# A change to a kernel

A Trainium2 kernel in raw Bass. Each change is traced through the code before it is run; then its result is given, and at the end why.

## The inputs

From the reference program:

~~~python
kernel_name = 'mk_hybrid_d1_jaxref_r4_53d7ef'
~~~

The reference program's inputs, by name, type and shape:

~~~text
L0_attn_a_X: float32 [2, 2048, 256]
L0_attn_a_ln1_w: float32 [2, 256]
L0_attn_a_ln1_b: float32 [2, 256]
L0_attn_a_ln2_w: float32 [2, 256]
L0_attn_a_ln2_b: float32 [2, 256]
L0_attn_a_WQ: float32 [2, 8, 256, 32]
L0_attn_a_WK: float32 [2, 8, 256, 32]
L0_attn_a_WV: float32 [2, 8, 256, 32]
L0_attn_a_gn_w: float32 [2, 256]
L0_attn_a_gn_b: float32 [2, 256]
L0_attn_a_WG: float32 [2, 256, 256]
L0_attn_a_WO: float32 [2, 256, 256]
L0_attn_a_ffn_w1: float32 [2, 256, 1024]
L0_attn_a_ffn_b1: float32 [2, 1024]
L0_attn_a_ffn_w2: float32 [2, 1024, 256]
L0_attn_a_ffn_b2: float32 [2, 256]
L0_attn_b_Wq: float32 [256, 256]
L0_attn_b_Wk: float32 [64, 256]
L0_attn_b_Wv: float32 [64, 256]
L0_attn_b_Wo: float32 [256, 256]
L0_attn_b_q_gain: float32 [16]
L0_attn_b_pair_mix: float32 [8, 2, 2]
L0_ffn_w_up: float32 [1024, 256]
L0_ffn_w_down: float32 [256, 1024]
~~~

## The kernel

This version passes the check below. Parts that the changes do not touch are left out, as marked.

~~~python
from contextlib import ExitStack
import numpy as np
import concourse.bass as bass
from concourse import mybir
F32 = mybir.dt.float32
F32R = mybir.dt.float32r
BF16 = mybir.dt.bfloat16
ALU = mybir.AluOpType
ACT = mybir.ActivationFunctionType
AX = mybir.AxisListType
P = 128
D = 256
# ... lines 13 to 15 left out
B, S = 2, 2048
L = 2
T = B * S
NT = T // P
TB = 4
NB = NT // TB
BT = TB * P
EPS = 1e-5
def at_least(eng, sem, value):
    if isinstance(value, int) and value <= 0:
        return
    eng.wait_ge(sem, value)
def apart(eng, waited):
    eng.sem_inc(waited, 1)
def skewed(eng, body, n, first=1, last=1):
# ... lines 31 to 39 left out
def live(idx, total):
    return not isinstance(idx, int) or 0 <= idx < total
def high_half(nc, job):
    src, hi, _ = job
    return nc.scalar.activation(hi, src, ACT.Copy)
def low_half(nc, job):
    src, hi, lo = job
# ... lines 47 to 49 left out
def last_block(b):
    return isinstance(b, int) and b == NB
# ... lines 52 to 55 left out
def at_start(idx):
    return isinstance(idx, int) and idx == 0
def ffn(nc, name, X, ident, lane, *, up, down, norm=None, hidden_bias=None, out_bias=None,
# ... lines 59 to 62 left out
    with ExitStack() as c:
        def sb(n, shape, dt=F32):
            return c.enter_context(nc.sbuf_tensor(f"{name}_{n}", shape, dt))
# ... lines 66 to 102 left out
        yp = [[bank(f"yp{k}{s}") for s in range(2)] for k in range(2)]
# ... lines 104 to 139 left out
        y_full = sem("y_full")
# ... lines 141 to 177 left out
        def fresh(b):
            return live(b, TOTAL) and not (ready and at_start(b)) and not done(b - 1)
# ... lines 180 to 227 left out
        def _(pool):
# ... lines 229 to 247 left out
            def window_gain():
# ... lines 249 to 252 left out
                nc.gpsimd.tensor_scalar(gain[:, 0:WH], gain[:, 0:WH], WD ** -0.5, None, ALU.mult).then_inc(gain_set, 1)
            def first_head_scales():
# ... lines 255 to 260 left out
                nc.gpsimd.tensor_tensor(rms[:, 2, :], rms[:, 1, :], window["gain"][:, :], ALU.mult).then_inc(head_scaled, 1)
# ... lines 262 to 275 left out
            def scales(b, k):
# ... lines 277 to 283 left out
                nc.gpsimd.tensor_scalar(work[:, 0, :], mv[:, k, :, 1], EPS, None, ALU.add).then_inc(work_done, 1)
# ... lines 285 to 287 left out
            def squared_scales(b, k):
# ... lines 289 to 292 left out
                nc.gpsimd.tensor_scalar(work[:, 0, :], var, EPS, None, ALU.add).then_inc(work_done, 1)
# ... lines 294 to 301 left out
                nc.gpsimd.tensor_scalar(work[:, 0, :], work[:, 2, :], 1e-8, None, ALU.mult).then_inc(work_done, 1)
# ... lines 303 to 306 left out
            def plain_scale(b, k):
# ... lines 308 to 310 left out
                nc.gpsimd.tensor_scalar(work[:, 0, :], mv[:, k, :, 1], EPS, None, ALU.add).then_inc(work_done, 1)
# ... lines 312 to 325 left out
            def add_squares(b, m):
# ... lines 327 to 329 left out
                nc.gpsimd.tensor_tensor(h_sq[:, m, :], h_sq[:, m, :], h_sq[:, m + 1, :], ALU.add).then_inc(sq_added, 1)
            def rows_rms(b):
# ... lines 332 to 336 left out
                nc.gpsimd.tensor_scalar(rms[:, 1, :], rms[:, 0, :], 1e-8, None, ALU.add).then_inc(rms_work, 1)
# ... lines 338 to 388 left out
        def _(dve):
# ... lines 390 to 431 left out
            def residual(b, k):
# ... lines 433 to 436 left out
                for s in range(2):
                    dve.wait_ge(y_full, 2 * b + s + 1)
# ... lines 439 to 443 left out
                    for t in (2 * s, 2 * s + 1):
                        one = rows(b, t).rearrange("p o d -> p (o d)")
                        nc.vector.scalar_tensor_tensor(out=one, in0=yp[k][s][:, (t % 2) * D:(t % 2 + 1) * D],
                                                       scalar=inv_rms[:, k, t:t + 1], in1=one,
                                                       op0=ALU.mult, op1=ALU.add).then_inc(y_done, 1)
            def centre_values():
                vw = values.rearrange("p k (h d) -> p k h d", h=H)
                dve.wait_ge(prefetched, 16 * len(loads))
                nc.vector.tensor_reduce(v_sums[:, :, :], vw, axis=AX.X, op=ALU.add).then_inc(v_summed, 1)
# ... lines 453 to 465 left out
            def ternary_piece(k):
                j, cols = k // 8, slice(BT * (k // 2 % 4), BT * (k // 2 % 4 + 1))
                src, out = make_ternary[j]
# ... lines 469 to 476 left out
            def mix_weights(step):
                wo, mix, out_hi, out_lo = window["wo"], window["mix"], window["out_hi"], window["out_lo"]
                for a in range(2):
# ... lines 480 to 484 left out
                    if step == 1:
                        dve.wait_ge(mix_first, a + 1)
                        nc.vector.scalar_tensor_tensor(out=mixed[:, 1, a, :], in0=wo[:, 1, :],
                                                       scalar=mix[:, 1, a:a + 1], in1=mixed[:, 0, a, :],
                                                       op0=ALU.mult, op1=ALU.add).then_inc(mix_whole, 1)
# ... lines 490 to 496 left out
            def first_square_sums():
                dve.wait_ge(v_cleared, 1)
                dve.wait_ge(sq_done, 1)
                nc.vector.tensor_reduce(window["sq_sum"][:, :], window["sq"][:, :, :],
                                        axis=AX.X, op=ALU.add).then_inc(sq_sum_done, 1)
# ... lines 502 to 505 left out
            def first_rotate():
                dve.wait_ge(raw_done, 1)
                heads, hd, rot = WH + WKV, WD // 2, window["rot"]
                src = window["raw"][:, 0, 0:heads * WD].rearrange("p (h d) -> p h d", h=heads)
# ... lines 510 to 517 left out
            def first_pad():
                heads, rot = WH + WKV, window["rot"]
                dve.wait_ge(rot_done, 1)
                nc.vector.tensor_tensor(rot[:, 0, :, :], rot[:, 0, :, :], rot[:, 1, :, :], ALU.add).then_inc(rot_sum_done, 1)
# ... lines 522 to 599 left out
        def _(act):
            def hidden(b, m):
                act.wait_ge(h_full, MF * b + m + 1)
                at_least(act, h_ready, MF * b + m - R + 1)
                if m == R - 1:
                    at_least(act, y_full, 2 * b)
                else:
                    at_least(act, h_used, (MF - 1) * (b if m >= R else b - 1) + (m - R) % MF + 1)
                if ternary and m in (1, 3, 7):
                    at_least(act, pool_sq, POOL_SQ * b + (m == 7))
                fn = ACT.Gelu if ternary else ACT.Silu
                bias = 0.0 if ternary else hidden_bias[:, m:m + 1]
                nc.scalar.activation(h[:, m % R, :], hp[m % 2][:, :], fn, bias=bias)
                nc.scalar.activation(h_hi[:, m % R, :], hp[m % 2][:, :], fn, bias=bias).then_inc(h_read, 1)
# ... lines 614 to 643 left out
            def for_next_stage(g, m):
# ... lines 645 to 655 left out
                if g == 2 and m >= 4 and make_ternary:
# ... lines 657 to 661 left out
                    src = make_ternary[j][0][:, 2 * BT * half:2 * BT * (half + 1)]
# ... lines 663 to 689 left out
        def _(pe):
            up_passes = [(xt_hi, w) for w in up] + [(xt_lo, up[0])]
            down_passes = [(h_hi, w) for w in down] + [(h_lo, down[0])]
            def up_product(b, m, k):
                if m == 0:
                    pe.wait_ge(xt_ready, KD * (b + 1))
                at_least(pe, h_read, MF * b + m - 1)
                todo = [(j, x, w) for j in range(KD) for x, w in up_passes]
                for n, (j, x, w) in enumerate(todo):
                    last = nc.tensor.matmul(hp[m % 2][:, :], w[:, j, m * P:(m + 1) * P], x[:, k, j, :],
                                            start=(n == 0), stop=(n == len(todo) - 1))
                last.then_inc(h_full, 1)
            def down_product(b, m, k, between=None):
# ... lines 703 to 705 left out
                for t in range(TB):
# ... lines 707 to 714 left out
                    if m == MF - 1 and t % 2 == 1:
                        last.then_inc(y_full, 1)
# ... lines 717 to 753 left out
            def transpose_sums(b):
                pe.wait_ge(sums_moved, b + 1)
                nc.tensor.transpose(sqp[:, 0:P], sq_sums[:, :], ident[:, :]).then_inc(ms_full, 1)
# ... lines 757 to 772 left out
            def made_before():
                if ready:
                    pe.sem_inc(tp_full, KD * BEGUN)
                if begun:
                    pe.sem_inc(h_full, MF)
                    pe.sem_inc(h_used, MF - 1)
                    pe.sem_inc(y_full, 2)
# ... lines 780 to 810 left out
H, HD = 8, 32
HG = 4
NG = H // HG
CPB = S // BT
def retention_tables():
# ... lines 816 to 823 left out
    cos = np.stack([dup(np.cos(angle) * up), dup(np.cos(angle) / up)], 1)
    sin = np.stack([dup(np.sin(angle) * up), dup(np.sin(angle) / up)], 1)
    sin[..., 0::2] *= -1.0
    rotary = np.stack([cos, sin], 1).reshape(S // P, P, 2, 2, HD).transpose(1, 0, 2, 3, 4)
    gamma = 1.0 - np.exp(np.linspace(np.log(1.0 / 32), np.log(1.0 / 128), H))
    p = np.arange(P, dtype=np.float64)[:, None]
    decay = np.repeat(gamma, HD)[None, :] ** -p
    group_eps = EPS * gamma[None, :] ** (-2.0 * p)
    row = np.arange(P)
    carry = np.stack([dup(vec)[row % HD] * gamma[HG * j + row // HD] ** P for j in range(NG)], 1)
    own = row[:, None] // HD == row[None, :] // HD
    state = carry[:, :, None] * own[:, None, :]
    causal = (row[None, :] >= row[:, None]).astype(np.float64)
    return {k: np.ascontiguousarray(v, np.float32) for k, v in
            dict(rotary=rotary, decay=decay, group_eps=group_eps, carry=carry, state_decay=state,
                 causal=causal).items()}
def retention(nc, name, X, ident, lane, *, qkv, gate, out_w, norm, gn, rotary, decay, group_eps, carry, state_decay,
              causal, next_up, next_down, next_bias, scratch, loads=(), halves=(), next_norm=None, first=None):
    with ExitStack() as c:
        def sb(n, shape, dt=F32):
            return c.enter_context(nc.sbuf_tensor(f"{name}_{n}", shape, dt))
        def sem(n):
            return nc.alloc_semaphore(f"{name}_{n}")
        HT = 2 * P
        if first is not None:
            v_sums = sb("v_weight_sums", [P, KD, H])
            table_set = sb("table_set", [P, 1])
        stats = sb("stats", [P, TB, 6])
        work = sb("scale_work", [P, 2, 2, TB])
# ... lines 853 to 859 stand in the diff
        pr = sb("probs", [P, 2, HG, NG, P])
        state = sb("state", [P, B, 2, NG, P])
        own_state = sb("own_state", [P, B, NG, HD])
        state_in = sb("state_in", [P, NG, HD])
# ... lines 864 to 867 left out
        sums = sb("sums", [P, 2, 2 * H])
        rstd = sb("rstd", [P, 2 * H])
# ... lines 870 to 874 left out
        sc = c.enter_context(nc.psum_tensor(f"{name}_sc", [P, HG, BT], F32))
        yp, kv, back, vp = (sc[:, h, HT:2 * HT] for h in range(HG))
# ... lines 877 to 906 left out
        qk_done = sem("qk_done")
# ... lines 908 to 914 left out
        pr_done = sem("pr_done")
        kv_full = sem("kv_full")
        in_done = sem("in_done")
        state_done = sem("state_done")
        y_full = sem("y_full")
        y_moved = sem("y_moved")
# ... lines 921 to 936 left out
        NH = NT // 2
        AHEAD = 2 * TB
# ... lines 939 to 942 left out
        def rows(i, at, t, n=1):
# ... lines 944 to 946 left out
        def fresh(b):
            return live(b, TOTAL) and not (first is None and at_start(b))
# ... lines 949 to 968 left out
        def _(pool):
            nc.gpsimd.memset(minus_half[:, :], -0.5).then_inc(consts_set, 1)
            nc.gpsimd.memset(state[:, :, :, :, :], 0.0).then_inc(consts_set, 1)
# ... lines 972 to 978 left out
            def scales(b, at):
                pool.wait_ge(mv_done, b + 1)
                at_least(pool, xn_done, b - 1)
                par = at % 2
# ... lines 983 to 985 left out
                nc.gpsimd.tensor_scalar(work[:, 0, kinds - 1, :], var, EPS, None, ALU.add).then_inc(eps_added, 1)
# ... lines 987 to 995 left out
                nc.gpsimd.tensor_tensor(work[:, 1, 0:kinds, :],
                                        mv[:, par, :, 0].unsqueeze(1).to_broadcast([P, kinds, TB]),
                                        scale[:, par, 0, 0:kinds, :], ALU.mult).then_inc(scale_work, 1)
                pool.wait_ge(scale_work, 2 * b + 2)
                apart(pool, pool_waited)
                nc.gpsimd.tensor_scalar(scale[:, par, 1, 0:kinds, :], work[:, 1, 0:kinds, :], -1.0, None, ALU.mult
                                        ).then_inc(scale_done, 1)
            def first_scale(b):
                pool.wait_ge(mv_done, b + 1)
                apart(pool, pool_waited)
                nc.gpsimd.tensor_scalar(work[:, 0, 0, :], mv[:, b, :, 1], 1.0 if first is None else 1.0 + EPS,
                                        EPS if first is None else EPS * EPS, ALU.mult, ALU.add).then_inc(eps_added, 1)
# ... lines 1008 to 1010 left out
            def scale_in_place(b):
                apart(pool, pool_waited)
                nc.gpsimd.tensor_scalar(work[:, 0, 1, :], mv[:, b, :, 1], EPS, None, ALU.add).then_inc(eps_added, 1)
# ... lines 1014 to 1017 left out
                nc.gpsimd.tensor_tensor(work[:, 1, 1, :], mv[:, b, :, 0], scale[:, b, 0, 1, :], ALU.mult
# ... lines 1019 to 1021 left out
                nc.gpsimd.tensor_scalar(scale[:, b, 1, 1, :], work[:, 1, 1, :], -1.0, None, ALU.mult
                                        ).then_inc(scale_done, 1)
            def second_scale():
                kinds = 2 if first is not None else 1
                pool.wait_ge(mv_done, NB + 2)
                pool.wait_ge(scale_work, 2 * NB + 1)
                apart(pool, pool_waited)
                nc.gpsimd.tensor_scalar(work[:, 0, 0, :], mv[:, 1, :, 1], EPS, None, ALU.add).then_inc(eps_added, 1)
                pool.wait_ge(eps_added, kinds * (NB + 1) + 1)
                nc.gpsimd.tensor_tensor(next_scale[:, 1, :], work[:, 0, 0, :], minus_half[:, 0:TB], ALU.pow
# ... lines 1032 to 1040 stand in the diff
                nc.gpsimd.tensor_tensor(rstd[:, :], sums[:, 1, :], minus_half[:, :], ALU.pow).then_inc(rstd_done, 1)
                pool.wait_ge(rstd_done, q + 1)
                groups = y[:, at % 2, :, :].rearrange("p t (h d) -> p (t h) d", h=H)
                nc.gpsimd.tensor_tensor(groups, groups, rstd[:, :].unsqueeze(2).to_broadcast([P, 2 * H, HD]),
                                        ALU.mult).then_inc(yn_done, 1)
            def gated(q, at):
                pool.wait_ge(yt_read, q + 1)
                half = at % 2
                nc.gpsimd.tensor_tensor(yt[:, :, :], yt[:, :, :], gt[:, at // 2 % 2, :, HT * half:HT * (half + 1)],
                                        ALU.mult).then_inc(gy_done, 1)
            def body(i):
                for k in range(U):
                    n = U * i + k - AHEAD
                    if live(n, NT):
                        rotary_sum(n, k)
                    if k % TB == TB - 1 and fresh(2 * i + k // TB):
# ... lines 1057 to 1067 left out
                    at = (k - AHEAD - 4) // 2
                    if k % 2 == 0 and live(4 * i + at, NH):
                        group_rstd(4 * i + at, at)
                    at = (k - AHEAD - 5) // 2
# ... lines 1072 to 1075 left out
        def _(dve):
            def centre_values():
                vw = first["values"].rearrange("p k (h d) -> p k h d", h=H)
                dve.wait_ge(qkv_loaded, 16)
                nc.vector.tensor_reduce(v_sums[:, :, :], vw, axis=AX.X, op=ALU.add).then_inc(v_summed, 1)
                dve.wait_ge(v_summed, 1)
                for j in range(KD):
                    last = nc.vector.scalar_tensor_tensor(
                        out=vw[:, j, :, :], in0=v_sums[:, j, :].unsqueeze(2).to_broadcast([P, H, HD]),
                        scalar=-1.0 / HD, in1=vw[:, j, :, :], op0=ALU.mult, op1=ALU.add)
# ... lines 1086 to 1098 left out
            def statistics(b, i, at, t):
                if t == 0:
                    at_least(dve, mv_done, b)
                if first is not None and not last_block(b) and not after_last(b) and (t == 0 or at_start(b)):
# ... lines 1103 to 1112 left out
            def input_low(b, j, at):
                dve.wait_ge(xt_read, KD * b + j + 1)
                par = at % 2
                nc.vector.tensor_tensor(xt_lo[:, par, j, :], xt[:, j, :], xt_hi[:, par, j, :].bitcast(F32),
# ... lines 1117 to 1128 stand in the diff
                                                   ALU.mult)
                last.then_inc(qk_read, 1)
            def masked(n, at):
# ... lines 1132 to 1137 stand in the diff
                                        causal[:, :].unsqueeze(1).unsqueeze(1).to_broadcast([P, HG, NG, P]),
                                        ALU.mult).then_inc(pr_done, 1)
            def values(n, at):
                dve.wait_ge(v_full, n + 1)
                at_least(dve, y_full, n - 1)
                nc.vector.tensor_tensor(v[:, at % 2, :, :].rearrange("p h d -> p (h d)"), vp, decay[:, :], ALU.mult
                                        ).then_inc(v_done, 1)
            def next_state(n, at):
                t, par = at % TB, at // TB % 2
                dve.wait_ge(kv_full, n + 1)
                at_least(dve, state_done, n if t else n - TB)
                nc.vector.tensor_tensor(state_in[:, :, :], kv[:, 0:NG * HD].rearrange("p (j e) -> p j e", j=NG),
                                        own_state[:, par, :, :], ALU.add).then_inc(in_done, 1)
                dve.wait_ge(in_done, n + 1)
                nc.vector.tensor_tensor(own_state[:, par, :, :], state_in[:, :, :],
                                        carry[:, :].unsqueeze(2).to_broadcast([P, NG, HD]), ALU.mult)
                nc.vector.tensor_tensor(state[:, par, (t + 1) % 2, :, :].rearrange("p j (h e) -> p j h e", h=HG),
                                        state_in[:, :, :].unsqueeze(2).to_broadcast([P, NG, HG, HD]),
                                        state_decay[:, :, :].rearrange("p j (h e) -> p j h e", h=HG), ALU.mult
                                        ).then_inc(state_done, 1)
            def square_sums(q):
                dve.wait_ge(sq_done, q + 1)
                at_least(dve, rstd_done, q)
                nc.vector.tensor_reduce(sums[:, 0, :], y_sq[:, :, :].rearrange("p t (h d) -> p (t h) d", h=H),
                                        axis=AX.X, op=ALU.add).then_inc(sq_sum_done, 1)
                dve.wait_ge(sq_sum_done, q + 1)
                nc.vector.tensor_tensor(sums[:, 1, :].rearrange("p (t h) -> p t h", t=2),
                                        sums[:, 0, :].rearrange("p (t h) -> p t h", t=2),
                                        group_eps[:, :].unsqueeze(1).to_broadcast([P, 2, H]), ALU.add
# ... lines 1167 to 1171 left out
            def residual(q, i, at):
# ... lines 1173 to 1176 left out
                nc.vector.tensor_tensor(x_rows, pj[1][:, :].rearrange("p (t d) -> p t d", t=2), x_rows, ALU.add
                                        ).then_inc(wo_done, 1)
            def first_normalise(b):
# ... lines 1180 to 1182 left out
                for t in range(TB):
                    last = nc.vector.tensor_scalar(xn[:, t, :], X[:, CPB * TB * b + t, :], mv[:, b, t, 0:1],
                                                   scale[:, b, 0, 0, t:t + 1],
                                                   ALU.subtract, ALU.mult)
                last.then_inc(xn_done, 1)
            def next_normalise():
                dve.wait_ge(next_scaled, 1)
                dve.wait_ge(tp_full, KD * (NB + 1))
                for t in range(TB):
                    last = nc.vector.tensor_scalar(xn[:, t, :], X[:, TB + t, :], mv[:, 1, t, 0:1],
                                                   next_scale[:, 1, t:t + 1], ALU.subtract, ALU.mult)
# ... lines 1194 to 1201 left out
                                        ).then_inc(h_ready, 1)
            def next_residual():
                for s in range(2):
                    dve.wait_ge(next_y_full, s + 1)
# ... lines 1206 to 1211 stand in the diff
                hidden_low(0)
                next_normalise()
                residual(NH - 3, i, NH - 3 - 4 * i)
                hidden_low(1)
# ... lines 1216 to 1229 left out
            def body(i):
# ... lines 1231 to 1233 left out
                for k in range(U):
                    n = U * i + k - AHEAD
                    if first is not None and at_start(n):
                        dve.wait_ge(rotary_loaded, 16 * 2)
                    if live(n, NT):
                        rotate(n, i, k - AHEAD)
# ... lines 1240 to 1255 left out
                    if k % 2 == 0:
                        at = (k - AHEAD - 4) // 2
                        if live(4 * i + at, NH):
                            square_sums(4 * i + at)
                        at = (k - AHEAD - 6) // 2
                        if live(4 * i + at, NH):
                            gated_low(4 * i + at)
                    else:
                        at = (k - AHEAD) // TB + 1
                        if fresh(2 * i + at) and not at_start(n - 1):
                            input_low(2 * i + at, k % TB // 2, at)
                        if first is not None and at_start(i) and k == U - 1:
                            own_low(2)
                            own_low(3)
# ... lines 1270 to 1277 stand in the diff
                        if k % TB < TB - 1:
                            statistics(2 * i + k // TB, i, k // TB, k % TB)
                        if k % TB == TB - 2:
                            statistics(2 * i + k // TB, i, k // TB, TB - 1)
# ... lines 1282 to 1299 left out
        def _(act):
# ... lines 1301 to 1308 left out
            def rows_in_place(b, i, at):
                for t in range(TB):
                    row = rows(i, at, t).rearrange("p o d -> p (o d)")
                    last = nc.scalar.activation(row, row, ACT.Identity, bias=scale[:, at % 2, 1, 1, t:t + 1],
                                                scale=scale[:, at % 2, 0, 1, t:t + 1])
                last.then_inc(x_done, 1)
            def own_high(j):
                high_half(nc, first["halves"][j]).then_inc(own_hi_done, 1)
            def inputs(b, j, at):
# ... lines 1318 to 1320 left out
                par = at % 2
# ... lines 1322 to 1335 left out
            def columns_out(n, at):
                act.wait_ge(y_full, n + 1)
                at_least(act, back_full, n - 1)
                nc.scalar.activation(y_cols[:, at % 2, :, :].rearrange("p j n -> p (j n)"), yp, ACT.Copy
                                     ).then_inc(y_moved, 1)
            def rows_out(n, q, at):
                act.wait_ge(back_full, n + 1)
                if at % 2 == 0:
                    at_least(act, yt_full, q - 1)
                nc.scalar.activation(y[:, at // 2 % 2, at % 2, :], back, ACT.Copy).then_inc(y_done, 1)
            def squares(q, at):
                act.wait_ge(y_done, 2 * q + 2)
                at_least(act, sq_sum_done, q)
                nc.scalar.activation(y_sq[:, :, :], y[:, at % 2, :, :], ACT.Square, scale=HD ** -0.5
# ... lines 1350 to 1361 left out
            def hidden(m):
                act.wait_ge(h_full, m + 1)
                at_least(act, h_ready, m - R + 1)
                at_least(act, h_used, m - R + 1)
                bias = next_bias[:, m:m + 1]
                nc.scalar.activation(h[:, m % R, :], hp[m % 2][:, :], ACT.Silu, bias=bias)
                nc.scalar.activation(h_hi[:, m % R, :], hp[m % 2][:, :], ACT.Silu, bias=bias).then_inc(h_read, 1)
            def next_inputs(j):
                act.wait_ge(next_tp_full, j + 1)
                act.wait_ge(xt_ready, KD * NB + j + 1)
                act.wait_ge(v_full, NT)
                for out in (xt[:, j, :], xt_hi[:, 1, j, :]):
                    last = nc.scalar.activation(out, next_tp[j], ACT.Identity,
# ... lines 1375 to 1388 stand in the diff
                hidden(2)
                gated_high(NH - 2)
                hidden(3)
                normed(NH - 1)
                hidden(4)
                gated_high(NH - 1)
                hidden(5)
                next_inputs(0)
                next_inputs(1)
                hidden(6)
                hidden(7)
            def body(i):
                if isinstance(i, int) and i == N + 1:
                    drain()
                    return
# ... lines 1404 to 1411 stand in the diff
                    if live(n - 3, NT):
                        rows_out(n - 3, q, k - AHEAD - 3)
                    if t % 2 == 0:
# ... lines 1415 to 1420 stand in the diff
                        if t == 0 and fresh(b + 1) and not at_start(b) and not at_start(b + 1):
                            normalise(b + 1, i, at + 1)
                            if first is not None and not last_block(b + 1):
                                rows_in_place(b + 1, i, at + 1)
                        if t == 2 and first is not None and at_start(b):
                            act.wait_ge(scale_done, 2)
                            rows_in_place(1, i, at + 1)
                        if live(n, NT):
                            gates(b, t // 2, at)
                    else:
                        if first is not None and at_start(i) and k == TB + 1:
# ... lines 1432 to 1437 stand in the diff
                            act.wait_ge(gate_loaded, 16)
                            own_high(3)
                        half = (k - AHEAD - 5) // 2
                        if live(4 * i + half, NH):
# ... lines 1442 to 1448 left out
                    if at_start(i) and k == U - 1 and first is not None:
                        act.wait_ge(scale_done, 1)
                        rows_in_place(0, i, 0)
# ... lines 1452 to 1469 left out
        def _(pe):
# ... lines 1471 to 1490 left out
            def project_values(n, at):
# ... lines 1492 to 1494 left out
                at_least(pe, pr_done, n - 1)
# ... lines 1496 to 1505 left out
            def transposes(b, j, m):
# ... lines 1507 to 1512 left out
                for t in range(TB):
                    last = nc.tensor.transpose(transposed(b, j)[:, t * P:(t + 1) * P], xn[:, t, j * P:(j + 1) * P],
                                               ident[:, :])
                last.then_inc(tp_full, 1)
            def transpose_heads(n, at):
                pe.wait_ge(qk_done, n + 1)
                at_least(pe, tq_done, n)
                for f in range(2):
                    for j in range(NG):
# ... lines 1522 to 1534 stand in the diff
                        strip = slice(HD * h, HD * (h + 1))
                        last = nc.tensor.matmul(sc[:, h, j * P:(j + 1) * P], qkt[strip, at % 2, 1, j, :],
                                                qkt[strip, at % 2, 0, j, :], start=True, stop=True)
                last.then_inc(sc_full, 1)
            def chunk_out(n, at):
                t, par = at % TB, at // TB % 2
# ... lines 1541 to 1556 stand in the diff
                        last = nc.tensor.matmul(yp[strip, j * P:(j + 1) * P], v[:, at % 2, HG * j + h, :],
                                                pr[:, at % 2, h, j, :], start=False, stop=(j == NG - 1))
                last.then_inc(y_full, 1)
            def transpose_back(n, at):
                pe.wait_ge(y_moved, n + 1)
                at_least(pe, y_done, n)
                if live(n + 1, NT):
                    pe.wait_ge(pr_done, n + 2)
                for j in range(NG):
                    last = nc.tensor.transpose(back[:, j * P:(j + 1) * P], y_cols[:, at % 2, j, :], ident[:, :])
                last.then_inc(back_full, 1)
            def transpose_outputs(q, at):
# ... lines 1569 to 1573 left out
                for j in range(KD):
                    for t in range(2):
                        col = j * HT + t * P
                        last = nc.tensor.transpose(tr[1][:, col:col + P], y[:, at % 2, t, j * P:(j + 1) * P],
                                                   ident[:, :])
# ... lines 1579 to 1594 left out
            def up_product(m):
                if m == 0:
                    pe.wait_ge(xt_ready, KD * (NB + 1))
                    pe.wait_ge(qk_read, NT)
                elif m == 1:
                    pe.wait_ge(tq_done, NT)
                else:
                    pe.wait_ge(h_read, m - 1)
                three(hp[m % 2][:, :], lambda a, j: next_up[a][:, j, m * P:(m + 1) * P], lambda a, j: xs[a][:, 0, j, :]
                      ).then_inc(h_full, 1)
# ... lines 1605 to 1617 left out
            def next_transposes(j):
                pe.wait_ge(next_xn_done, 1)
                if j == 1:
                    pe.wait_ge(y_done, NT)
                for t in range(TB):
                    last = nc.tensor.transpose(next_tp[j][:, t * P:(t + 1) * P], xn[:, t, j * P:(j + 1) * P], ident[:, :])
# ... lines 1624 to 1633 stand in the diff
                up_product(2)
                down_product(0)
                up_product(3)
                out_product(NH - 2)
                down_product(1)
                transpose_outputs(NH - 1, NH - 1)
                up_product(4)
                down_product(2)
                up_product(5)
# ... lines 1643 to 1646 left out
                up_product(6)
                down_product(4)
                up_product(7)
# ... lines 1650 to 1652 left out
            def body(i):
# ... lines 1654 to 1656 left out
                for k in range(U):
                    n, t = U * i + k - AHEAD, k % TB
                    b, at = 2 * i + (k - AHEAD) // TB, (k - AHEAD) // TB
                    if live(n, NT):
                        project_heads(n, b, k - AHEAD)
                    if at_start(n) and first is None:
# ... lines 1663 to 1668 stand in the diff
                        if live(n, NT):
                            gate_product(b, t // 2, 4 * i + (k - AHEAD) // 2, at)
                        if fresh(b + 1) and not at_start(n):
                            transposes(b + 1, t // 2, 4 * i + (k - AHEAD) // 2 + 2)
                    else:
                        half = (k - AHEAD - 7) // 2
                        if live(4 * i + half, NH):
                            out_product(4 * i + half)
                        half = (k - AHEAD - 5) // 2
                        if live(4 * i + half, NH):
# ... lines 1679 to 1686 stand in the diff
                        transpose_back(n - 2, k - 2)
            skewed(pe, body, N, first=2, last=2)
WH, WKV, WD = 16, 4, 16
WIN = 64
# ... lines 1691 to 1694 left out
def window_tables():
# ... lines 1696 to 1698 left out
    cos, sin = np.cos(angle), np.sin(angle)
    tab = np.stack([np.concatenate([cos, cos], 1), np.concatenate([sin, -sin], 1)], 1)
# ... lines 1701 to 1703 left out
    own, before = np.where(m <= n, 0.0, MASKED), np.where(m > n, 0.0, MASKED)
# ... lines 1705 to 1710 left out
def window_attention(nc, name, X, ident, lane, *, qkv, out_w, gain, win_rotary, masks, ident_b, ident_r, minus_half,
                     padded, kt, v_odd, v_even, raw, sq, sq_sum, rms, rot):
    R = 4
    with ExitStack() as c:
        def sb(n, shape, dt=F32):
            return c.enter_context(nc.sbuf_tensor(f"{name}_{n}", shape, dt))
        def sem(n):
            return nc.alloc_semaphore(f"{name}_{n}")
        NH = WH + WKV
# ... lines 1720 to 1739 left out
        sc = c.enter_context(nc.psum_tensor(f"{name}_sc", [P, WKV, BT], F32))
# ... lines 1741 to 1778 left out
        y_full = sem("y_full")
        y_moved = sem("y_moved")
# ... lines 1781 to 1793 left out
        def fresh(n):
            return live(n, NT) and not (isinstance(n, int) and n < TB)
# ... lines 1796 to 1817 left out
        def _(pool):
# ... lines 1819 to 1828 left out
            def next_scales():
# ... lines 1830 to 1832 left out
                nc.gpsimd.tensor_scalar(next_work[:, 0, :], var, EPS, None, ALU.add).then_inc(next_work_done, 1)
# ... lines 1834 to 1847 left out
            def norm_scale(n, k):
# ... lines 1849 to 1851 left out
                nc.gpsimd.tensor_scalar(work[:, :], mv[:, k % 2, 1:2], EPS, None, ALU.add).then_inc(eps_added, 1)
# ... lines 1853 to 1869 left out
            def head_scales(n):
# ... lines 1871 to 1875 left out
                nc.gpsimd.tensor_tensor(rms[:, 2, :], rms[:, 1, :], gain[:, :], ALU.mult).then_inc(rms_done, 1)
# ... lines 1877 to 1902 left out
        def _(dve):
# ... lines 1904 to 1940 left out
            def normalise(n, i, k, lag):
                dve.wait_ge(scale_done, n + 1)
                at_least(dve, tp_full, n - 1)
                par = (k - lag) % 2
# ... lines 1945 to 1951 left out
            def rotate(n, i, k, lag):
# ... lines 1953 to 1955 left out
                src = raw[:, at % 2, 0:NH * WD].rearrange("p (h d) -> p h d", h=NH)
# ... lines 1957 to 1966 left out
            def square_sums(n):
# ... lines 1968 to 1970 left out
                nc.vector.tensor_reduce(head_sums(n)[:, :], sq[:, :, :],
                                        axis=AX.X, op=ALU.add).then_inc(sq_sum_done, 1)
# ... lines 1973 to 1980 left out
            def pad(n, k):
# ... lines 1982 to 1984 left out
                nc.vector.tensor_tensor(
                    padded[:, k % 2, :, :, 0:WD].rearrange("p c g d -> p (c g) d"), rot[:, 0, :, :],
                    rms[:, 2, :].unsqueeze(2).to_broadcast([P, NH, WD]), ALU.mult).then_inc(padded_done, 1)
# ... lines 1988 to 1996 left out
            def divide(n, k):
# ... lines 1998 to 2002 left out
                nc.vector.tensor_tensor(yn[:, :, :].rearrange("p c (e d) -> p (c e) d", d=WD), rows[:, :, 0:WD],
                                        inv[:, k % 2, :].unsqueeze(2).to_broadcast([P, NC * PAIRS * WKV, WD]),
                                        ALU.mult).then_inc(yn_done, 1)
# ... lines 2006 to 2015 left out
            def residual(n, i, k, lag):
                dve.wait_ge(wo_full, C0 + n + 1)
                x_row = X[:, row(i, k, lag), :].rearrange("p o d -> p (o d)")
                nc.vector.tensor_tensor(x_row, pj[:, 0:D], x_row, ALU.add).then_inc(wo_done, 1)
# ... lines 2020 to 2078 left out
        def _(act):
# ... lines 2080 to 2115 left out
            def columns_out(n):
                act.wait_ge(y_full, n + 1)
                at_least(act, back_full, n)
                nc.scalar.activation(y_cols[:, :, :].rearrange("p c n -> p (c n)"), wide[:, :], ACT.Copy
                                     ).then_inc(y_moved, 1)
# ... lines 2121 to 2177 left out
        def _(pe):
# ... lines 2179 to 2215 left out
            def transpose_keys(n, k):
# ... lines 2217 to 2219 left out
                nc.tensor.transpose(tr[:, D:D + P], padded[:, k % 2, 2 * PAIRS, :, :].rearrange("p g d -> p (g d)"),
                                    ident[:, :]).then_inc(tk_full, 1)
# ... lines 2222 to 2266 left out
            def weighted(n, k):
# ... lines 2268 to 2280 left out
                last.then_inc(y_full, 1)
            def transpose_back(n):
                pe.wait_ge(y_moved, n + 1)
                for s in range(NC * PAIRS):
                    last = nc.tensor.transpose(wide[:, s * P:(s + 1) * P], y_cols[:, s, :], ident[:, :])
                last.then_inc(back_full, 1)
# ... lines 2287 to 2363 left out
def hybrid_block(nc, d, out):
    x_blocks = d["x"].rearrange("(b q) d -> b q d", q=BT)
    out_blocks = out.rearrange("(b q) d -> b q d", q=BT)
    with ExitStack() as ctx:
        def sb(n, shape, dt=F32, at=ctx):
            return at.enter_context(nc.sbuf_tensor(n, shape, dt))
# ... lines 2370 to 2375 left out
        kept = {n: sb(f"c_{n}", list(d[n].shape)) for n in ("ident", "ln1", "ln2", "gn", "b1", "b2")}
        ident = kept["ident"]
# ... lines 2378 to 2396 left out
        win_stage, at = {}, 0
        for n in ("win_wqkv", "win_wo", "pair_mix", "q_gain", "win_rotary", "win_masks"):
            src = d[n].rearrange("(k p) n -> p k n", p=P) if n == "win_wqkv" else d[n]
# ... lines 2400 to 2453 left out
        NH = WH + WKV
# ... lines 2455 to 2471 left out
def lay_out(i):
# ... lines 2473 to 2484 left out
    return dict(
# ... lines 2486 to 2498 left out
        ident=np.eye(P, dtype=np.float32),
# ... lines 2500 to 2512 left out
~~~

## The check

Each version is built for the chip and then run in the instruction-level simulator with its race detector on. The run must end, and the outputs must be finite and agree with the reference within bounds. A version can fail by a data race, a semaphore race, a deadlock, NaN or inf, wrong values, a read of memory that it has not written, or a refusal by the build. The simulator fills memory that was never written with NaN and refuses most reads of bytes that still belong to an earlier tile. The race detector takes semaphore waits and drains, with what follows from them, as order. Queue order serves between TensorE's matmuls and transposes, except in the row-tile case below; on another engine it does not order a compute instruction's write after an earlier compute instruction's read, whatever the distance. It also counts as data races, when nothing orders them, two engines on one PSUM bank and 32-partition quadrant, reads included; two matmuls from different row tiles of one tiling mode into one bank and quadrant; and two Pool instructions in which different Q7 cores both read or both write the same 16 partitions, the cores being counted from each operand's start partition. A wait on an engine's compute instruction covers its earlier compute instructions. Most reads of SBUF or PSUM bytes last written under another tensor's name are refused, padding included.

## Change 1, to the kernel above

~~~diff
--- before.py
+++ after.py
@@ -853,7 +853,7 @@
         scale = sb("scale", [P, 2, 2, 2, TB])
         minus_half = sb("minus_half", [P, 2 * H])
         xn, xt, xt_hi, xt_lo, mv, next_scale = lane
-        qk = sb("qk", [P, 2, 2, H, HD])
+        qk = sb("qk", [P, TB, 2, H, HD])
         qk_sin = sb("qk_sin", [P, 2, 2, H, HD])
         v = sb("v", [P, 2, H, HD])
         qkt = sb("qkt", [P, 2, 2, NG, P])
@@ -1032,9 +1032,8 @@
                                         ).then_inc(next_scaled, 1)
             def rotary_sum(n, at):
                 pool.wait_ge(qk_read, n + 1)
-                r = at % 2
-                nc.gpsimd.tensor_tensor(qk[:, r, :, :, :], qk[:, r, :, :, :], qk_sin[:, r, :, :, :], ALU.add
-                                        ).then_inc(qk_done, 1)
+                r, whole_ = at % 2, qk[:, at % TB, :, :, :]
+                nc.gpsimd.tensor_tensor(whole_, whole_, qk_sin[:, r, :, :, :], ALU.add).then_inc(qk_done, 1)
             def group_rstd(q, at):
                 pool.wait_ge(var_done, q + 1)
                 at_least(pool, yn_done, q)
@@ -1117,12 +1116,13 @@
                                         ALU.subtract).then_inc(xt_ready, 1)
             def rotate(n, i, at):
                 dve.wait_ge(qk_full, n + 1)
-                at_least(dve, kv_full, n - 1)
+                at_least(dve, kv_full, n - 3)
+                at_least(dve, qk_done, n - 1)
                 r, t, pair = at % 2, at % TB, i + at // TB // 2
                 src = pj[0][:, :].rearrange("p (a h d) -> p a h d", a=2, h=H)
                 tab = rotary[:, bass.ds(TB * pair + t, 1), :, :, :].rearrange("p o f a d -> p (o f) a d")
                 cos = tab[:, 0, :, :].unsqueeze(2).to_broadcast([P, 2, H, HD])
-                nc.vector.tensor_tensor(qk[:, r, :, :, :], src, cos, ALU.mult)
+                nc.vector.tensor_tensor(qk[:, t, :, :, :], src, cos, ALU.mult)
                 for o in range(2):
                     sin = tab[:, 1, :, o::2].unsqueeze(2).to_broadcast([P, 2, H, HD // 2])
                     last = nc.vector.tensor_tensor(qk_sin[:, r, :, :, o::2], src[:, :, :, 1 - o::2], sin,
@@ -1132,6 +1132,8 @@
                 dve.wait_ge(sc_full, n + 1)
                 if live(n + 1, NT):
                     dve.wait_ge(v_full, n + 2)
+                else:
+                    dve.wait_ge(y_full, n)
                 at_least(dve, y_full, n - 1)
                 nc.vector.tensor_tensor(pr[:, at % 2, :, :, :],
                                         sc[:, :, 0:HT].rearrange("p h (j n) -> p h j n", j=NG),
@@ -1206,6 +1208,7 @@
                     two = X[:, 2 * s:2 * s + 2, :]
                     nc.vector.tensor_tensor(two, next_y[s].rearrange("p (t d) -> p t d", t=2), two, ALU.add)
             def drain(i):
+                next_state(NT - 2, NT - 2)
                 masked(NT - 1, NT - 1)
                 square_sums(NH - 2)
                 gated_low(NH - 3)
@@ -1270,8 +1273,8 @@
                         at = (k - AHEAD - 7) // 2
                         if live(4 * i + at, NH):
                             residual(4 * i + at, i, at)
-                    if live(n - 1, NT):
-                        next_state(n - 1, k - 1)
+                    if live(n - 2, NT):
+                        next_state(n - 2, k - 2)
                     if at_start(i) and k >= TB:
                         pass
                     elif fresh(2 * i + k // TB) or (after_last(2 * i + k // TB) and i == N):
@@ -1375,14 +1378,14 @@
                                                 bias=next_norm[:, 1, j:j + 1], scale=next_norm[:, 0, j:j + 1])
                 last.then_inc(next_xt_read, 1)
             def drain():
-                columns_out(NT - 2, NT - 2)
                 rows_out(NT - 3, NH - 2, NT - 3)
                 squares(NH - 2, NH - 2)
+                columns_out(NT - 2, NT - 2)
                 gated_high(NH - 3)
                 hidden(0)
+                hidden(1)
+                rows_out(NT - 2, NH - 1, NT - 2)
                 columns_out(NT - 1, NT - 1)
-                rows_out(NT - 2, NH - 1, NT - 2)
-                hidden(1)
                 rows_out(NT - 1, NH - 1, NT - 1)
                 squares(NH - 1, NH - 1)
                 normed(NH - 2)
@@ -1404,8 +1407,6 @@
                 for k in range(U):
                     n, t = U * i + k - AHEAD, k % TB
                     b, at = 2 * i + (k - AHEAD) // TB, (k - AHEAD) // TB
-                    if live(n - 2, NT):
-                        columns_out(n - 2, k - 2)
                     if at_start(n - 2):
                         inputs(1, 0, 1)
                     q = 4 * i + (k - AHEAD - 3) // 2
@@ -1415,6 +1416,8 @@
                         half = (k - AHEAD - 4) // 2
                         if live(4 * i + half, NH):
                             squares(4 * i + half, half)
+                        if live(n - 2, NT):
+                            columns_out(n - 2, k - 2)
                         half = (k - AHEAD - 6) // 2
                         if live(4 * i + half, NH):
                             gated_high(4 * i + half)
@@ -1432,6 +1435,8 @@
                             act.wait_ge(early_loaded, 16 * len(first["early"]))
                         if fresh(b + 1) and not at_start(n - 1):
                             inputs(b + 1, t // 2, at + 1)
+                        if live(n - 2, NT):
+                            columns_out(n - 2, k - 2)
                         if first is not None and at_start(i) and k == U - 1:
                             act.wait_ge(v_centred, 1)
                             own_high(2)
@@ -1522,13 +1527,14 @@
                         col = (f * NG + j) * P
                         last = nc.tensor.transpose(
                             tr[0][:, col:col + P],
-                            qk[:, at % 2, f, HG * j:HG * (j + 1), :].rearrange("p h d -> p (h d)"), ident[:, :])
+                            qk[:, at % TB, f, HG * j:HG * (j + 1), :].rearrange("p h d -> p (h d)"), ident[:, :])
                 last.then_inc(tq_full, 1)
             def scores(n, at):
                 pe.wait_ge(tq_done, n + 1)
                 pe.wait_ge(v_done, n + 1)
-                at_least(pe, y_moved, n)
-                at_least(pe, in_done, n)
+                at_least(pe, pr_done, n)
+                at_least(pe, y_moved, n - 1)
+                at_least(pe, in_done, n - 1)
                 at_least(pe, y_done, n - 1)
                 for j in range(NG):
                     for h in range(HG):
@@ -1541,16 +1547,20 @@
                 if at_start(n):
                     pe.wait_ge(consts_set, 3)
                 pe.wait_ge(pr_done, n + 1)
+                at_least(pe, y_moved, n)
+                at_least(pe, in_done, n)
                 for j in range(NG):
                     for h in range(HG):
                         strip = slice(HD * h, HD * (h + 1))
-                        last = nc.tensor.matmul(kv[strip, j * HD:(j + 1) * HD], qk[:, at % 2, 1, HG * j + h, :],
+                        last = nc.tensor.matmul(kv[strip, j * HD:(j + 1) * HD], qk[:, at % TB, 1, HG * j + h, :],
                                                 v[:, at % 2, HG * j + h, :], start=True, stop=True)
                 last.then_inc(kv_full, 1)
                 at_least(pe, state_done, n if t else n - TB)
                 for j in range(NG):
-                    nc.tensor.matmul(yp[:, j * P:(j + 1) * P], state[:, par, t % 2, j, :],
-                                     qkt[:, at % 2, 0, j, :], start=(j == 0), stop=False)
+                    for h in range(HG):
+                        strip = slice(HD * h, HD * (h + 1))
+                        nc.tensor.matmul(yp[strip, j * P:(j + 1) * P], state[:, par, t % 2, j, strip],
+                                         qkt[:, at % 2, 0, j, :], start=(j == 0), stop=False)
                 for j in range(NG):
                     for h in range(HG):
                         strip = slice(HD * h, HD * (h + 1))
@@ -1624,10 +1634,11 @@
                 last.then_inc(next_tp_full, 1)
             def drain():
                 scores(NT - 1, NT - 1)
+                chunk_out(NT - 2, NT - 2)
                 up_product(0)
+                up_product(1)
+                transpose_back(NT - 2, NT - 2)
                 chunk_out(NT - 1, NT - 1)
-                transpose_back(NT - 2, NT - 2)
-                up_product(1)
                 out_product(NH - 3)
                 transpose_back(NT - 1, NT - 1)
                 transpose_outputs(NH - 2, NH - 2)
@@ -1663,6 +1674,8 @@
                         pe.sem_inc(tp_full, KD)
                     if live(n - 1, NT):
                         scores(n - 1, k - 1)
+                    if live(n - 2, NT):
+                        chunk_out(n - 2, k - AHEAD - 2)
                     if live(n, NT):
                         project_values(n, k - AHEAD)
                     if t % 2 == 0:
@@ -1679,8 +1692,6 @@
                             transpose_outputs(4 * i + half, half)
                     if live(n, NT):
                         transpose_heads(n, k)
-                    if live(n - 1, NT):
-                        chunk_out(n - 1, k - AHEAD - 1)
                     if at_start(n - 1):
                         transposes(1, 0, 2)
                     if live(n - 2, NT):
~~~

### Trace

1. Hunks in order.
- `qk` grows from 2 to TB=4 slots, adding 2·2·256·4 = 4096 bytes per partition.
- `rotary_sum` uses `qk` slot `at % TB`, with `qk_sin` still on `at % 2`.
- `rotate` waits `kv_full` n-3 and `qk_done` n-1, and writes slot t.
- `masked` gets an `else` wait on `y_full` n.
- DVE drain gains `next_state(NT - 2)`, and the DVE body calls `next_state(n - 2)`.
- ACT drain and body move `columns_out`.
- `transpose_heads` reads the new slot.
- `scores` waits `pr_done` n, `y_moved` n-1 and `in_done` n-1.
- `chunk_out` waits `y_moved` n and `in_done` n. Its state product is split into four 32-column strips.
- PE drain and body run `chunk_out` one chunk later, after the next `scores`.

2. Banks. `sc` is [P, 4, 512] fp32, 2 KiB per h, so each h is one bank. `yp, kv, back, vp = (sc[:, h, HT:2 * HT] ...)` puts yp in the upper half of bank 0, kv in bank 1, back in bank 2 and vp in bank 3. Scores take the lower half of all four. Anything that touches yp therefore shares bank 0 with the scores of head 0.

3. Slots of `qk`. Does `rotate(8)` overwrite a slot still read? It writes slot 0, last used by chunk 4. `kv_full >= 5` covers `chunk_out(4)`, whose kv products read it. `qk_sin` slot 0 was read by `rotary_sum(6)`; `qk_done >= 7` covers that. First trips n=0..3 have untouched slots. The last, n=31, writes slot 3 after `kv_full >= 28`, which is chunk 27. `AHEAD` is 8, so k and k-AHEAD give the same remainder by 4. Closed.

4. Two-slot buffers under the later `chunk_out`. `values(n)` writes v[n%2], which `chunk_out(n-2)` reads; `y_full >= n-1` is exactly that chunk. `masked(n-1)` writes a `pr` slot read by `chunk_out(n-3)`; its `y_full >= n-2` covers it. `transpose_heads(n)` follows `chunk_out(n-2)` on PE, so a copy into `qkt` that waits on `tq_full` is behind the old reader. The wait lines of that copy are left out. The argument `k - AHEAD - 2` at k=0 is -10: t = 2 and par = 1, the preceding block, as n-2 demands.

5. State product. Strip h of `state` as stationary has K=128, M=32, output `yp[strip]`, quadrant h. Each quadrant gets `start` at j=0, which clears bits in bank 0 × that quadrant. j=1 finds clear bits and overwrites; the v·pr products then add on the same columns. Lower-half data is kept, since the Trainium skill's PSUM page says only bits are cleared. K is 128 throughout these products, so no pair of row tiles arises. The columns outside a strip are not lost, as each strip is computed. Values hold.

6. Deadlock. At PE iteration n: `scores(n-1)` needs `pr_done >= n-1` (`masked(n-2)`), `y_moved >= n-2` and `in_done >= n-2`. `chunk_out(n-2)` needs `y_moved >= n-2` and `in_done >= n-2`, that is `columns_out(n-3)` and `next_state(n-3)`, both from the previous iteration. `project_values(n)` then lets `masked(n-1)` go. In the drain, `masked(31)` needs `y_full >= 31` from `chunk_out(30)`, which needs only `masked(30)` and older work. No cycle shows.

7. TensorE against the readers. Does `chunk_out(n-2)` write bank 0 while DVE reads scores n-1? In the body `masked(n-1)` waits `v_full >= n+1`, and `project_values(n)` is issued after `chunk_out(n-2)`; matmuls complete in order. In the drain the new `dve.wait_ge(y_full, n)` takes that place. `transpose_back(n-2)` waits `pr_done >= n`. PE against DVE is ordered.

8. ACT against DVE on bank 0. Before the change, `scores(n)` waited `y_moved >= n`, so `columns_out(n-1)` had ended before scores n existed, hence before `masked(n)`. Now `scores(n)` waits only `y_moved >= n-1`. The stronger wait moved into `chunk_out(n)`, which itself stands behind `pr_done >= n+1`, so it does nothing for `masked(n)`.

9. Is another order left between `columns_out(30)` and `masked(31)`? NT is 32. PE drain: `scores(31)`, `chunk_out(30)`, `up_product(0)`. `scores(31)` needs `y_moved >= 30`, which is `columns_out(29)`. `chunk_out(30)` raises `y_full` to 31.
- ACT: `columns_out(30)` waits `y_full >= 31` and `back_full >= 29`, then reads `yp`: bank 0, columns 256..511, all four quadrants.
- DVE: `next_state(30)` needs `kv_full >= 31`; `masked(31)` needs `sc_full >= 32`, `y_full >= 31` and `y_full >= 30`, then reads `sc[:, :, 0:HT]`: bank 0, columns 0..255, all quadrants.

Both are released by the same increment. Neither names `y_moved` or `pr_done` of the other.

10. Indirect paths. The preceding ACT work is `rows_out(29)`, with `back_full >= 30`; that `transpose_back(29)` waited `pr_done >= 31`, which is `masked(30)`, not 31. `squares(14)` waits `sq_sum_done >= 14`, an older step. On DVE, `next_state(30)` waits on PE and DVE semaphores only. No path from `columns_out(30)` to `masked(31)`, nor back, is printed. Both functions are whole on the page.

11. Mid-run, n=12: `columns_out(10)` starts at `y_full >= 11`, while `masked(11)` starts at `sc_full >= 12`, `v_full >= 13`. `project_values(12)` prints `pr_done >= 11`; some of its waits are left out and could only affect these trips, not the drain, where `masked(31)` does not use `v_full`. Different columns do not help: the PSUM page says ScalarE-read with VectorE-read on one bank × quadrant collides, disjoint columns included.

12. Remaining places. `rows_out(n-3)` on bank 2 is finished before `masked(n-1)`, as `scores(n-1)` waits `y_done >= n-2`. `next_state` and `masked` share DVE. `scores(n-1)` on bank 1 against `next_state(n-3)` is closed by `in_done >= n-2`. `y_cols` slots are closed by `back_full >= n-1`. The 4096 extra bytes cannot be totalled from the printed allocations.

13. Weighing. Data flow, values and progress look sound. The uncovered pair is ACT's read of yp for chunk n-1 and DVE's masked read of scores n, both in bank 0, with the drain pair fully visible. The forecast is a PSUM bank conflict reported as a data race.

Verdict before the run: it fails with a data race (chance of passing: 10 in 100).

### Result

The version failed with a data race.

~~~text
PsumBankConflict: PSUM bank conflict (core 0): DVE READ(ret0_sc) and the earlier Activation READ(ret0_sc) both use PSUM bank 4, partitions 0-31, and nothing orders them: the earlier instruction is Activation instruction #22 and engine DVE is only synchronized with Activation instructions through #19.
Prior Instruction I-1424 : ACT Activation wait:S[ret0_y_full]>=1 out=[dt.float32@ret0_y_cols_set:[[512, 128], [1, 256]]] in=[dt.float32@ret0_sc_set+256:[[2048, 128], [1, 256]], 0, 1, 0] func=ActivationFunctionType.Copy  update:S[ret0_y_moved]++1
Current Instruction I-453 : DVE TensorTensor wait:S[ret0_v_full]>=3 out=[dt.float32@ret0_probs_set+1024:[[2048, 128], [1, 1024]]] in=[dt.float32@ret0_sc_set:[[2048, 128], [512, 4], [1, 256]], dt.float32@causal_set:[[128, 128], [0, 4], [0, 2], [1, 128]]] op=AluOpType.mult  update:S[ret0_pr_done]++1
~~~

## Trying a fix

Steps 8 and 11 found this. I-1424, waiting `ret0_y_full>=1`, is `columns_out(0)`; I-453, waiting `ret0_v_full>=3`, is `masked(1)`; both read bank 4. `masked(n)` needs `y_moved >= n`; restoring that in `scores(n)` would deadlock, because `chunk_out(n-1)` now follows it.

~~~diff
--- before.py
+++ after.py
@@ -1135,4 +1135,5 @@
                 else:
                     dve.wait_ge(y_full, n)
+                at_least(dve, y_moved, n)
                 at_least(dve, y_full, n - 1)
                 nc.vector.tensor_tensor(pr[:, at % 2, :, :, :],
~~~

`y_moved >= n` puts `columns_out(n-1)` before `masked(n)`, and `pr_done` with `y_full` already puts `columns_out(n)` after it, in body and drain. `columns_out(n-1)` needs `chunk_out(n-1)`, which needs only `masked(n-1)`, so the printed lines show no cycle. The risk is a left-out ACT wait ahead of the moved call, or a second race hidden by the first. No storage is added. A pass is likely. Chance of passing: 86 in 100.

The patched version passed the check.

The run confirms the cause and clears the body and drain pairs without a deadlock; the patched version was not run on a chip. The patch cures the fault and gives up the overlap of `columns_out(n-1)` with `masked(n)`, which the bank forbids. The forecast's "which needs only `masked(n-1)`" is false: `chunk_out(n-1)` also waits `y_moved`, `in_done` and `state_done`.

## Why change 1 failed

Before the change, `at_least(pe, y_moved, n)` in `scores(n)` gave the order, and `masked(n)` inherited it through `sc_full`. The rule is in the check and in the Trainium skill's PSUM page: a ScalarE read and a VectorE read on one bank and quadrant collide, disjoint columns included. By that page, overlapping reads on a chip raise the error and mostly return wrong data, so the results on a chip would be at risk too wherever the two reads meet in time (not run).

The trace in hindsight. The forecast before the change's run was right. Step 8 decided it, finding that the wait moved into `chunk_out(n)` "does nothing for `masked(n)`", and steps 9 and 10 showed the same for `columns_out(30)` with `masked(31)`. These steps hold. The run stopped at chunks 0 and 1, so the unpatched drain pair is not run.

Step 11 left open whether omitted waits of `project_values` protect the body trips; the result shows that they do not at chunk 1. Step 4 left the `qkt` copy's wait unseen, and step 12 left the space total unformed; the patched version, which keeps both, passed the check. The trace named no second fault, and the run of the patched version showed none.

To carry over. When a wait moves from the producer of one part of a PSUM bank to a later instruction, check every pair of accesses by two different engines to one quadrant of that bank, reads with reads included, for the transitive order the old wait gave, even where their columns are disjoint.
